# A change to a kernel

A Trainium2 kernel in raw Bass. Each change is traced through the code before it is run; then its result is given, and at the end why.

## The inputs

From the reference program:

~~~python
kernel_name = 'mk_audio_tower_d1_tok_audfeat4096_r4_644864'
~~~

The reference program's inputs, by name, type and shape:

~~~text
x: float32 [16, 64, 2048]
L0_tok_conv_in_w: float32 [128, 64, 7]
L0_tok_dw_w: float32 [128, 1, 5]
L0_tok_dw_b: float32 [128]
L0_tok_pw_w: float32 [128, 128, 1]
L0_tok_gn1_w: float32 [128]
L0_tok_gn1_b: float32 [128]
L0_tok_gn2_w: float32 [128]
L0_tok_gn2_b: float32 [128]
L0_attn_w_qa: float32 [1024, 384]
L0_attn_g_qa: float32 [384]
L0_attn_w_qb: float32 [384, 6144]
L0_attn_w_kva: float32 [1024, 192]
L0_attn_g_kva: float32 [128]
L0_attn_w_kvb: float32 [128, 8192]
L0_attn_w_o: float32 [4096, 1024]
L0_ffn_W_base: float32 [1024, 1024]
L0_ffn_b_base: float32 [1024]
L0_ffn_W_router: float32 [8, 1024]
L0_ffn_A: float32 [8, 16, 1024]
L0_ffn_B: float32 [8, 1024, 16]
~~~

## The kernel

This version passes the check below. Parts that the changes do not touch are left out, as marked.

~~~python
from contextlib import ExitStack
import concourse.bass as bass
from concourse import mybir
F32 = mybir.dt.float32
F16 = mybir.dt.float16
I32 = mybir.dt.int32
ALU = mybir.AluOpType
ACT = mybir.ActivationFunctionType
AX = mybir.AxisListType
B, CI, T, CH = 16, 64, 2048, 128
TAPS, PAD, DW_TAPS, DW_PAD = 7, 3, 5, 2
XW = T + 2 * PAD
PAIRS = (TAPS + 1) // 2
D = T // 2
P = 128
KT = D // P
QR, KVR, RD, NH = 384, 128, 64, 32
# ... lines 18 to 20 left out
CHUNK = 512
HEADS = 4
# ... lines 23 to 26 left out
RAW_Q, RAW_K, RAW_V, RAW_O, RAW_R = 0, QR, QR + P, QR + 2 * P, QR + 2 * P + D
RAW = RAW_R + QT * RD
NE, RANK = 8, 16
HA = NE * RANK + NE
# ... lines 31 to 51 left out
def wait_apart(eng, passed, *waits):
    for sem, value in waits:
        eng.wait_ge(sem, value)
    eng.sem_inc(passed, 1)
class Chain:
    def __init__(self, eng, sem, batch, per, passed=None):
        self.eng, self.sem, self.base, self.per, self.n = eng, sem, batch * per, per, 0
        self.passed = passed
    def __call__(self, ins, apart=True):
        self.n += 1
        assert self.n <= self.per
        ins.then_inc(self.sem, 1)
        if self.n < self.per and apart:
            if self.passed:
                wait_apart(self.eng, self.passed, (self.sem, self.base + self.n))
            else:
                self.eng.wait_ge(self.sem, self.base + self.n)
def rsqrt_by_power(pool, link, y, v, power, t):
    link(pool.tensor_tensor(y, v, power, ALU.pow))
    link(pool.tensor_tensor(t, y, y, ALU.mult))
    link(pool.tensor_tensor(t, t, v, ALU.mult))
# ... lines 73 to 79 stand in the diff
            return ctx.enter_context(nc.sbuf_tensor(name, shape, dt))
        def pb(name):
            return ctx.enter_context(nc.psum_tensor(name, [P, CHUNK], F32))
        def sem(name):
            return ctx.enter_context(nc.semaphore(name))
        x_f = keep["wide0"]
        x_h = [keep["wide1"][:, :].bitcast(F16)[:, i * XW:(i + 1) * XW] for i in range(2)]
        x_l = [sb(f"x_l{i}", [P, XW], F16) for i in range(2)]
        y1 = [sb(f"y1_{i}", [P, T]) for i in range(2)]
        g1 = sb("g1", [P, T + 2 * DW_PAD])
        dw = sb("dw", [P, D])
        hid = sb("hid", [P, D])
        hid2 = sb("hid_hl", [P, 2 * D], F16)
        ht = sb("ht", [P, 2 * KT, P], F16)
        q_g, k_g = sb("q_g", [P, QR]), sb("k_g", [P, KVR])
        kr_a, kr_b, kr2 = sb("kr_a", [P, RD]), sb("kr_b", [P, RD]), sb("kr2", [P, 2 * RD])
        lat2 = sb("lat2", [P, 2, QR + 2 * RD], F16)
        bn1, bn2, bn3 = sb("bn1", [P, 4, 6]), sb("bn2", [P, 2, 6]), sb("bn3", [P, 2, 6])
        st = sb("st", [P, 4])
        s = sb("s", [P, 4])
        half = sb("half", [P, 2])
        msq, gv, gy, yg, gt, c12 = (sb(n, [P, w]) for n, w in (
            ("msq", 2), ("gv", 2), ("gy", 2), ("yg", 2), ("gt", 2), ("c12", 4)))
        st3 = sb("st3", [P, 2])
# ... lines 104 to 113 stand in the diff
        w_hi, w_lo = {n: sem(f"{n}_hi") for n in ("wc", "wqk")}, {n: sem(f"{n}_lo") for n in ("wc", "wqk")}
        quarter = KT * (QR + KVR + RD) // 4
        QUARTERS = [slice(k * quarter, (k + 1) * quarter) for k in range(4)]
        (pool_passed, dve_passed, sp_passed, zeroed, zeroed_x, head_loaded, head_hi, head_lo, x_loaded, x_hi,
         x_lo, conv_done, y1_copied, bn1_done, st1_ready, st2_ready, stat_done, s_copied, gn_step, gelu1_done,
         dw_step, pw_scaled, pw_done, bn2_done, gelu2_done, bn3_step, ln_step, hid_done, hid_hi, hid_lo,
         hid_turned, proj_done, ss_done, rms_step, rinv_done, q_taken, kr_step, lat_hi, lat_lo, kc_hi, kc_lo,
         lat_turned, kc_turned) = (sem(n) for n in (
             "pool_passed dve_passed tsp_passed zeroed zeroed_x head_loaded head_hi head_lo x_loaded x_hi "
             "x_lo conv_done y1_copied bn1_done st1_ready st2_ready stat_done s_copied gn_step gelu1_done "
             "dw_step pw_scaled pw_done bn2_done gelu2_done bn3_step ln_step hid_done hid_hi hid_lo "
             "hid_turned proj_done ss_done rms_step rinv_done q_taken kr_step lat_hi lat_lo kc_hi kc_lo "
             "lat_turned kc_turned").split())
        ZEROED = 5
        GN_STEPS, LN_STEPS, RMS_STEPS, KR_STEPS = 11, 8, 7, 5
        params, gains, resid = keep["params"], keep["gains"], keep["resid"]
        lat, kc = keep["lat"], keep["kc"]
        cos, sin = keep["consts"][:, P:P + RD], keep["consts"][:, P + RD:P + 2 * RD]
        wc_h = keep["wc_h"][:, :].rearrange("p (m c) -> p m c", m=PAIRS)
        wc_l = keep["wc_l"][:, :].rearrange("p (m c) -> p m c", m=PAIRS)
        wqk_h = keep["wqk_h"][:, :].rearrange("p (k n) -> p k n", k=KT)
        wqk_l = keep["wqk_l"][:, :].rearrange("p (k n) -> p k n", k=KT)
        GN1 = 6
        UN = 1.0 / (LN_S * AW_S)
        HEAD = 2 * CHUNK + 8
        lags = list(range(AHEAD, TAIL + 1))
        block = ctx.enter_context(nc.Block())
        def need(eng, sem, value, most):
            value = min(value, most)
            if value > 0:
                eng.wait_ge(sem, value)
        @block.sync
        def _(sp):
            def load(b, lo, hi, done):
                xs = x_d[b:b + 1, :, :].rearrange("a c t -> (a c) t")
                for rows, pad in ((slice(0, CI), PAD), (slice(CI, P), PAD - 1)):
                    at = slice(max(lo - pad, 0), min(hi - pad, T))
                    sp.dma_start(x_f[rows, at.start + pad:at.stop + pad], xs[:, at]).then_inc(done, 16)
            def body(i, p, ok):
                if ok(PROJ):
                    b = i - PROJ
                    sp.wait_ge(hid_lo, b + 1)
                    need(sp, proj_done, b, B)
# ... lines 157 to 161 left out
                if ok(TAIL):
                    b = i - TAIL
# ... lines 164 to 169 left out
                if i == B - 2:
                    sp.wait_ge(x_hi, B)
                    sp.wait_ge(x_lo, B)
                    sp.dma_start(keep["wide0"][:, 0:RAW], heads_d[0, :, :]).then_inc(raw_loaded[0], 16)
                if i == B:
                    sp.wait_ge(conv_done, 4 * B)
                    sp.dma_start(keep["wide1"][:, 0:RAW], heads_d[1, :, :]).then_inc(raw_loaded[1], 16)
# ... lines 177 to 180 left out
            sp.dma_start(keep["params"][:, :], params_d).then_inc(w_loaded["params"], 16)
            sp.dma_start(raw["pw"], pw_d).then_inc(w_loaded["pw"], 16)
            sp.dma_start(raw["wqk"], wqk_d).then_inc(w_loaded["wqk"], 16)
            sp.dma_start(keep["consts"][:, :], consts_d).then_inc(w_loaded["consts"], 16)
            sp.dma_start(keep["gains"][:, :], rows_d.partition_broadcast(P)).then_inc(w_loaded["gains"], 16)
            pipeline(sp, body, -1, lags, TAIL)
# ... lines 187 to 189 left out
        def _(act):
            scales = {"wc": CW_S, "wqk": AW_S}
            def weights_high(n, at=slice(None)):
                act.wait_ge(w_loaded[n], 16)
                act.activation(keep[f"{n}_h"][:, at], raw[n][:, at], ACT.Copy, scale=scales[n]
                               ).then_inc(w_hi[n], 1)
            def x_high(b):
                p = b % 2
                at = slice(None)
                if b == 0:
                    act.wait_ge(head_loaded, 32)
                    act.activation(x_h[0][:, 0:HEAD], x_f[:, 0:HEAD], ACT.Copy).then_inc(head_hi, 1)
                    weights_high("wc")
                    at = slice(HEAD, XW)
                act.wait_ge(x_loaded, b * 32 + 32)
                need(act, conv_done, b * 4 - 4, 4 * B)
                act.activation(x_h[p][:, at], x_f[:, at], ACT.Copy).then_inc(x_hi, 1)
            def copy_y1(i, p, c):
# ... lines 208 to 214 stand in the diff
            def squares(b):
                act.wait_ge(proj_done, b + 1)
                need(act, rms_step, b * RMS_STEPS, B * RMS_STEPS)
                need(act, ss_done, b * 2, 2 * B)
                act.activation(junk[:, :], q_ps[:, 0:QR], ACT.Square, scale=UN * QR ** -0.5,
                               accum_out=ss[:, 0:1]).then_inc(ss_done, 1)
                act.wait_ge(ss_done, b * 2 + 1)
                act.activation(junk[:, 0:KVR], kv_ps[:, 0:KVR], ACT.Square, scale=UN * KVR ** -0.5,
                               accum_out=ss[:, 1:2]).then_inc(ss_done, 1)
            def body(i, p, ok):
                if ok(PROJ):
                    b = i - PROJ
                    act.wait_ge(ln_step, b * LN_STEPS + LN_STEPS)
                    need(act, hid_lo, b, B)
                    act.activation(hid[:, :], resid[:, b * D:(b + 1) * D], ACT.Identity, bias=lc[:, 0:1],
                                   scale=ly[:, 0:1]).then_inc(hid_done, 1)
                    act.wait_ge(hid_done, b + 1)
                    need(act, hid_turned, b * 16, B * 16)
                    act.activation(hid2[:, 0:D], hid[:, :], ACT.Copy, scale=LN_S).then_inc(hid_hi, 1)
                if ok(TAIL) and i - TAIL + PROJ >= B:
                    squares(i - TAIL)
                if i == 0:
                    act.wait_ge(w_loaded["pw"], 16)
# ... lines 238 to 265 stand in the diff
                    b = i - TAIL
                    act.wait_ge(rinv_done, b + 1)
                    act.wait_ge(kr_step, b * KR_STEPS + KR_STEPS)
                    need(act, lat_turned, b * 16, B * 16)
                    act.activation(lat2[:, 0, 0:QR], q_g[:, :], ACT.Copy, scale=rinv[:, 0:1]).then_inc(lat_hi, 1)
                    act.activation(lat2[:, 0, QR:], kr2[:, :], ACT.Copy, scale=QC_S).then_inc(lat_hi, 1)
                    act.activation(kc[:, b * 2 * P:b * 2 * P + P], k_g[:, :], ACT.Copy, scale=rinv[:, 1:2]
                                   ).then_inc(kc_hi, 1)
                if ok(PROJ) and i < B:
                    squares(i - PROJ)
            act.wait_ge(zeroed, ZEROED)
            pipeline(act, body, -1, lags, TAIL)
        @block.gpsimd
        def _(pool):
            pool.memset(g1[:, 0:DW_PAD], 0.0).then_inc(zeroed, 1)
            pool.memset(g1[:, DW_PAD + T:], 0.0).then_inc(zeroed, 1)
            pool.memset(st[:, :], 1.0).then_inc(zeroed, 1)
            pool.memset(half[:, :], -0.5).then_inc(zeroed, 1)
            pool.memset(keep["mean_mat"][:, :], 1.0 / P).then_inc(zeroed, 1)
            def x_low(b):
                wait_apart(pool, pool_passed, (x_hi, b + 1))
                p = b % 2
                pool.tensor_tensor(x_l[p][:, :], x_f[:, :], x_h[p][:, :], ALU.subtract).then_inc(x_lo, 1)
            def group_norms(i):
# ... lines 290 to 296 stand in the diff
                mean, sq = s[:, 0:4:2], s[:, 1:4:2]
                scale, bias = c12[:, 0:4:2], c12[:, 1:4:2]
                link(pool.tensor_tensor(msq[:, :], mean, mean, ALU.mult))
                link(pool.tensor_tensor(msq[:, :], sq, msq[:, :], ALU.subtract))
                link(pool.tensor_scalar(gv[:, :], msq[:, :], 0.0, GN_EPS * GN_SCALE ** 2, ALU.max, ALU.add))
                link(pool.tensor_tensor(gy[:, :], gv[:, :], half[:, :], ALU.pow))
                link(pool.tensor_tensor(yg[:, :], gy[:, :], params[:, GN1:GN1 + 4:2], ALU.mult), apart=False)
                link(pool.tensor_tensor(gt[:, :], gy[:, :], gy[:, :], ALU.mult))
                link(pool.tensor_tensor(gt[:, :], gt[:, :], gv[:, :], ALU.mult))
                link(pool.tensor_scalar(gt[:, :], gt[:, :], -0.5, 1.5, ALU.mult, ALU.add))
                link(pool.tensor_tensor(scale, yg[:, :], gt[:, :], ALU.mult))
                link(pool.tensor_tensor(msq[:, :], mean, scale, ALU.mult))
                link(pool.tensor_tensor(bias, params[:, GN1 + 1:GN1 + 4:2], msq[:, :], ALU.subtract))
                assert link.n == GN_STEPS
            def latent_scales(b):
                waits = [(ss_done, b * 2 + 2)]
                if b >= 1:
                    waits.append((rinv_done, b))
                wait_apart(pool, pool_passed, *waits)
                link = Chain(pool, rms_step, b, RMS_STEPS, pool_passed)
# ... lines 317 to 321 left out
                link(pool.tensor_tensor(nrm[:, :], rv[:, :], rt[:, :], ALU.mult))
                link(pool.tensor_scalar(nrm[:, :], nrm[:, :], LN_S * AW_S / QC_S, RMS_EPS * LN_S * AW_S / QC_S,
                                        ALU.mult, ALU.add))
                assert link.n == RMS_STEPS
            def layer_norm(b):
                waits = [(bn3_step, b * 3 + 3)]
                if b >= 1:
                    waits.append((hid_done, b))
                wait_apart(pool, pool_passed, *waits)
                link = Chain(pool, ln_step, b, LN_STEPS, pool_passed)
                link(pool.tensor_scalar(lv[:, :], st3[:, 1:2], LN_EPS, None, ALU.add))
                link(pool.tensor_tensor(ly[:, :], lv[:, :], half[:, 0:1], ALU.pow))
                link(pool.tensor_scalar(lm[:, :], st3[:, 0:1], -1.0, None, ALU.mult), apart=False)
                link(pool.tensor_tensor(lt[:, :], ly[:, :], ly[:, :], ALU.mult))
                link(pool.tensor_tensor(lt[:, :], lt[:, :], lv[:, :], ALU.mult))
                link(pool.tensor_scalar(lt[:, :], lt[:, :], -0.5, 1.5, ALU.mult, ALU.add))
                link(pool.tensor_tensor(ly[:, :], ly[:, :], lt[:, :], ALU.mult))
                link(pool.tensor_tensor(lc[:, :], lm[:, :], ly[:, :], ALU.mult))
                assert link.n == LN_STEPS
# ... lines 341 to 352 stand in the diff
        @block.vector
        def _(dve):
            dve.memset(x_f[:, 0:PAD], 0.0).then_inc(zeroed_x, 1)
            dve.memset(x_f[:, PAD - 1 + T:], 0.0).then_inc(zeroed_x, 1)
            def low(out, src, scale, high, done):
                dve.scalar_tensor_tensor(out=out, in0=src, scalar=scale, in1=high, op0=ALU.mult,
                                         op1=ALU.subtract).then_inc(done, 1)
            def weights_low(n, scale, at=slice(None), part=0):
                dve.wait_ge(w_hi[n], part + 1)
                low(keep[f"{n}_l"][:, at], raw[n][:, at], scale, keep[f"{n}_h"][:, at], w_lo[n])
            def stats1(i, p, c):
                dve.wait_ge(y1_copied, i * 4 + (c + 1))
                dve.bn_stats(bn1[:, c, :], y1[p][:, c * CHUNK:(c + 1) * CHUNK]).then_inc(bn1_done, 1)
                if i == 1:
                    weights_low("wqk", AW_S, QUARTERS[c], c)
            def mean_and_square(ready, b, out, bn):
                link = Chain(dve, ready, b, 2)
                link(dve.bn_aggr(out, bn))
                link(dve.scalar_tensor_tensor(out=out[:, 1:2], in0=out[:, 0:1], scalar=out[:, 0:1],
                                              in1=out[:, 1:2], op0=ALU.mult, op1=ALU.add))
            def tap(b, k):
                dve.wait_ge(dw_step, b * DW_TAPS + k)
                dve.scalar_tensor_tensor(out=dw[:, :], in0=g1[:, k:k + 2 * D - 1:2],
                                         scalar=params[:, k:k + 1], in1=dw[:, :],
                                         op0=ALU.mult, op1=ALU.add).then_inc(dw_step, 1)
            def hid_low(b):
                dve.wait_ge(hid_hi, b + 1)
                need(dve, hid_turned, b * 16, B * 16)
                low(hid2[:, D:2 * D], hid[:, :], LN_S, hid2[:, 0:D], hid_lo)
            def take_latents(b):
# ... lines 383 to 385 left out
                for out, src, table in ((kr_a[:, :], kv_ps[:, KVR:KVR + RD], cos),
                                        (kr_b[:, 0:HR], kv_ps[:, KVR + HR:KVR + RD], sin[:, 0:HR]),
                                        (kr_b[:, HR:RD], kv_ps[:, KVR:KVR + HR], sin[:, HR:RD])):
                    dve.scalar_tensor_tensor(out=out, in0=src, scalar=KR, in1=table, op0=ALU.mult,
                                             op1=ALU.mult).then_inc(kr_step, 1)
                need(dve, lat_lo, b * 2, 2 * B)
                need(dve, kc_lo, b, B)
                dve.tensor_tensor(q_g[:, :], q_ps[:, 0:QR], gains[:, 0:QR], ALU.mult).then_inc(q_taken, 1)
                dve.tensor_tensor(k_g[:, :], kv_ps[:, 0:KVR], gains[:, QR:QR + KVR], ALU.mult
                                  ).then_inc(q_taken, 1)
            def add_rotary(b):
                dve.wait_ge(kr_step, b * KR_STEPS + 3)
                for hf in range(2):
                    dve.tensor_tensor(kr2[:, hf * RD:(hf + 1) * RD], kr_a[:, :], kr_b[:, :], ALU.add
                                      ).then_inc(kr_step, 1)
            def latents_low(b):
                dve.wait_ge(lat_hi, b * 2 + 2)
                dve.wait_ge(kc_hi, b + 1)
                low(lat2[:, 1, 0:QR], q_g[:, :], rinv[:, 0:1], lat2[:, 0, 0:QR], lat_lo)
                low(lat2[:, 1, QR:], kr2[:, :], QC_S, lat2[:, 0, QR:], lat_lo)
                at = b * 2 * P
                low(kc[:, at + P:at + 2 * P], k_g[:, :], rinv[:, 1:2], kc[:, at:at + P], kc_lo)
            def body(i, p, ok):
                if i == -1:
                    dve.wait_ge(head_hi, 1)
                    dve.tensor_tensor(x_l[0][:, 0:HEAD], x_f[:, 0:HEAD], x_h[0][:, 0:HEAD], ALU.subtract
                                      ).then_inc(head_lo, 1)
                    weights_low("wc", CW_S)
                    dve.wait_ge(x_hi, 1)
                    dve.tensor_tensor(x_l[0][:, HEAD:], x_f[:, HEAD:], x_h[0][:, HEAD:], ALU.subtract
                                      ).then_inc(x_lo, 1)
                if i == 2:
                    for n in ("consts", "gains"):
                        dve.wait_ge(w_loaded[n], 16)
# ... lines 420 to 447 stand in the diff
                    for hf in range(2):
                        dve.bn_stats(bn3[:, hf, :], resid[:, b * D + hf * CHUNK:b * D + (hf + 1) * CHUNK]
                                     ).then_inc(bn3_step, 1)
                    waits = [(bn3_step, b * 3 + 2)]
                    if b >= 1:
# ... lines 453 to 472 stand in the diff
            dve.wait_ge(w_loaded["params"], 16)
            pipeline(dve, body, -1, lags, TAIL)
        @block.tensor
        def _(pe):
            def conv(i, p, c):
                if i == 0 and c < 2:
# ... lines 479 to 485 stand in the diff
                        if i == 0 and c < 2:
                            pe.wait_ge(head_lo, 1)
                        else:
# ... lines 489 to 503 stand in the diff
                need(pe, kr_step, b * KR_STEPS - 2, KR_STEPS * B)
                pe.wait_ge(hid_turned, b * 16 + 16)
                for k in range(KT):
                    for n, (h, w) in enumerate(((0, wqk_h), (0, wqk_l), (KT, wqk_h))):
                        lhs = ht[:, h + k, :]
                        first, end = k == 0 and n == 0, k == KT - 1 and n == 2
                        pe.matmul(q_ps[:, 0:QR], lhs, w[:, k, 0:QR], start=first, stop=end)
                        last = pe.matmul(kv_ps[:, 0:KVR + RD], lhs, w[:, k, QR:QR + KVR + RD],
                                         start=first, stop=end)
                last.then_inc(proj_done, 1)
            def body(i, p, ok):
                if i == 1:
                    pe.wait_ge(zeroed, ZEROED)
                    pe.wait_ge(pw_scaled, 1)
                if i == 3:
                    pe.wait_ge(w_lo["wqk"], 4)
                if ok(0):
                    conv(i, p, 0)
                if ok(MID) or ok(HID):
# ... lines 523 to 538 stand in the diff
    if isinstance(value, int):
        return value
    register = eng.alloc_register(None)
    eng.reg_mov(register, value)
    return eng.snap(register, min_val=0, max_val=most)
class Round:
    def __init__(self, eng, t, parity=None):
        self.eng, self.t, self.known, self.kept = eng, t, isinstance(t, int), {}
        self.parity = t % 2 if self.known else parity
    def held(self, name, value, most):
        if name not in self.kept:
            self.kept[name] = fresh(self.eng, value, most)
        return self.kept[name]
    @property
    def slot(self):
# ... lines 554 to 564 left out
    def half(self):
        if self.parity is not None:
            return self.parity * (HEADS * CHUNK)
        return self.held("half", (self.t % 2) * (HEADS * CHUNK), HEADS * CHUNK)
# ... lines 569 to 571 left out
def attention_phase(nc, keep, raw_loaded, heads_d):
    with ExitStack() as ctx:
        def sb(name, shape, dt=F32):
            return ctx.enter_context(nc.sbuf_tensor(name, shape, dt))
        def pb(name, dt=F32):
            return ctx.enter_context(nc.psum_tensor(name, [P, CHUNK], dt))
        def sem(name):
            return ctx.enter_context(nc.semaphore(name))
        raws = [keep["wide0"], keep["wide1"]]
        wp_h, wp_l = sb("wp_h", [P, 2, QT, HEADS, P], F16), sb("wp_l", [P, 2, QT, HEADS, P], F16)
        wr_h, wr_l = sb("wr_h", [P, 2, QT, HEADS * RD], F16), sb("wr_l", [P, 2, QT, HEADS * RD], F16)
        m_h, m_l = sb("m_h", [P, 2 * HEADS * D], F16), sb("m_l", [P, 2 * HEADS * D], F16)
        qp_h, qp_l = sb("qp_h", [P, 2 * HEADS * CHUNK], F16), sb("qp_l", [P, 2 * HEADS * CHUNK], F16)
# ... lines 585 to 588 left out
        halves = sb("halves", [P, 2 * CHUNK], F16)
        p_h, p_l = halves[:, 0:CHUNK], halves[:, CHUNK:2 * CHUNK]
# ... lines 591 to 593 left out
        qp_ps, prod_ps, rope_ps = pb("qp_ps"), pb("prod_ps"), pb("rope_ps")
        s_ps, av_ps, out_ps = pb("s_ps"), pb("av_ps"), [pb("out_ps0"), pb("out_ps1")]
# ... lines 596 to 602 left out
        resid = keep["resid"]
        cos, sin = keep["consts"][:, P:P + RD], keep["consts"][:, P + RD:P + 2 * RD]
        lat, kc = keep["lat"], keep["kc"]
        qct_h, qct_l = lat[:, 0:QT, :], lat[:, QT + 1:2 * QT + 1, :]
        kr_h, kr_l, kct_h, kct_l = (lat[:, n, :] for n in (QT, 2 * QT + 1, 2 * QT + 2, 2 * QT + 3))
        EXP_SCALE = QK ** -0.5 / (QP_S * KC_S)
# ... lines 609 to 640 left out
        def _(act):
            def high(out, src, scale, done):
                act.activation(out, src, ACT.Copy, scale=scale).then_inc(done, 1)
            def prod_high(h, p, sd, k, part, bank, fresh):
# ... lines 645 to 652 left out
                else:
                    if not fresh:
                        act.wait_ge(out_done, h * 8 - 31)
                    high(m_h[:, bass.ds((sd * HEADS + k) * D + (part - 1) * CHUNK, CHUNK)], bank[:, :],
                         M_S, prod_hi)
            def query_high(r, j, bank=qp_ps):
# ... lines 659 to 661 left out
                high(qp_h[:, bass.ds(r.half + j * CHUNK, CHUNK)], bank[:, :],
# ... lines 663 to 680 left out
            def body(before, now, after, more):
# ... lines 682 to 685 left out
                for j in range(QUAD):
# ... lines 687 to 690 left out
                    for h in range(HEADS):
                        act.activation(prob[:, h, :], s_ps[:, h * P:(h + 1) * P], ACT.Exp,
                                       bias=nmx[:, h:h + 1], scale=EXP_SCALE,
# ... lines 694 to 710 left out
        def _(dve):
            def low(out, src, scale, high, done):
                dve.scalar_tensor_tensor(out=out, in0=src, scalar=scale, in1=high, op0=ALU.mult,
                                         op1=ALU.subtract).then_inc(done, 1)
            def prod_low(h, p, sd, k, part, bank):
# ... lines 716 to 726 left out
                else:
                    at = bass.ds((sd * HEADS + k) * D + (part - 1) * CHUNK, CHUNK)
                    low(m_l[:, at], bank[:, :], M_S, m_h[:, at], prod_lo)
            def query_low(r, j, bank=qp_ps):
                dve.wait_ge(qp_hi, r.slot + (j + 1))
                at = bass.ds(r.half + j * CHUNK, CHUNK)
# ... lines 733 to 752 left out
            def add_out(r, j, hf):
                dve.wait_ge(out_done, r.slot * 2 + (j * 2 + hf + 1))
                at = bass.ds(r.tok * (D // P) + (j * D + hf * CHUNK), CHUNK)
                dve.scalar_tensor_tensor(out=resid[:, at], in0=out_ps[hf][:, :], scalar=1.0 / (O_S * M_S),
                                         in1=resid[:, at], op0=ALU.mult, op1=ALU.add).then_inc(out_added, 1)
# ... lines 758 to 764 left out
            def body(before, now, after, more):
                for j in range(QUAD):
# ... lines 767 to 777 left out
                    dve.reciprocal(rrec[:, :], rsum[:, :]).then_inc(norm_step, 1)
# ... lines 779 to 799 left out
                if not after:
                    for hf in range(2):
                        add_out(now, QUAD - 1, hf)
# ... lines 803 to 805 left out
        def _(pe):
            def products(h, p, part, bank, free):
# ... lines 808 to 812 left out
                if part == 0:
                    for k in range(QT):
                        last = pe.matmul(bank[:, k * P:(k + 1) * P], raw[:, RAW_Q + k * P:RAW_Q + (k + 1) * P],
                                         raw[:, RAW_K:RAW_K + P], start=True, stop=True)
                else:
                    at = RAW_O + (part - 1) * CHUNK
                    last = pe.matmul(bank[:, :], raw[:, RAW_V:RAW_V + P], raw[:, at:at + CHUNK],
                                     start=True, stop=True)
                last.then_inc(prod_done, 1)
            def queries(r, j, bank=qp_ps, free=0):
# ... lines 823 to 827 left out
                for w, q in ((wp_h, qct_h), (wp_l, qct_h), (wp_h, qct_l)):
                    for k in range(QT):
                        last = pe.matmul(bank[:, :],
                                         w[:, bass.ds(side, 1), k, j, :].rearrange("p a n -> p (a n)"),
                                         q[:, k, bass.ds(tok, CHUNK)], start=n == 0, stop=n == 3 * QT - 1)
                        n += 1
                last.then_inc(qp_done, 1)
            def rope(r, j):
# ... lines 836 to 841 left out
                for q, w in ((qct_h, wr_h), (qct_h, wr_l), (qct_l, wr_h)):
                    for k in range(QT):
                        last = pe.matmul(rope_ps[:, 0:HEADS * RD], q[:, k, bass.ds(tok + j * P, P)],
# ... lines 845 to 847 left out
                last.then_inc(rope_done, 1)
            def score_operands(r, j):
                keys = bass.ds(fresh(pe, r.tok, TOK - QUAD * P) + j * P, P)
                half = fresh(pe, r.half, HEADS * CHUNK)
                q = [bass.ds(half + (j * P + h * CHUNK), P) for h in range(HEADS)]
# ... lines 853 to 858 left out
            def scores(r, j, operands):
# ... lines 860 to 870 left out
                for h in range(HEADS):
                    pe.matmul(out[h], zt[:, h, :], rope_h, start=False, stop=False)
                    last = pe.matmul(out[h], zt[:, h, :], rope_l, start=False, stop=h == HEADS - 1)
                last.then_inc(s_done, 1)
            def outputs(r, j):
# ... lines 876 to 879 left out
                for hf in range(2):
                    if not r.known or r.t or j:
                        pe.wait_ge(out_added, r.slot * 2 + (j * 2 + hf - 1))
                    for h in range(HEADS):
                        at = bass.ds(side * (HEADS * D) + (h * D + hf * CHUNK), CHUNK)
                        pe.matmul(out_ps[hf][:, :], ot_h[:, h, :], m_h[:, at], start=h == 0, stop=False)
                        pe.matmul(out_ps[hf][:, :], ot_h[:, h, :], m_l[:, at], start=False, stop=False)
                        last = pe.matmul(out_ps[hf][:, :], ot_l[:, h, :], m_h[:, at], start=False,
                                         stop=h == HEADS - 1)
                    last.then_inc(out_done, 1)
# ... lines 890 to 928 left out
def ffn_phase(nc, keep, wb_d, ha_d, lb_d, bias_d, out_d):
    with ExitStack() as ctx:
        def sb(name, shape, dt=F32):
            return ctx.enter_context(nc.sbuf_tensor(name, shape, dt))
        def pb(name):
            return ctx.enter_context(nc.psum_tensor(name, [P, CHUNK], F32))
        def sem(name):
            return ctx.enter_context(nc.semaphore(name))
        stage = sb("stage", [P, KT, D])
        raw_ha, raw_lb = sb("raw_ha", [P, KT * HA]), sb("raw_lb", [P, D])
        wb_h, wb_l = sb("wb_h", [P, KT, D], F16), sb("wb_l", [P, KT, D], F16)
        ha_h, ha_l = sb("ha_h", [P, KT, HA], F16), sb("ha_l", [P, KT, HA], F16)
        lb_h, lb_l = sb("lb_h", [P, D], F16), sb("lb_l", [P, D], F16)
        bias = sb("bias", [P, D])
        hid = sb("hid2", [P, D])
        hid_h, hid_l = sb("hid_h", [P, D], F16), sb("hid_l", [P, D], F16)
        ht_h = [sb(f"fht_h{i}", [P, KT, P], F16) for i in range(2)]
        ht_l = [sb(f"fht_l{i}", [P, KT, P], F16) for i in range(2)]
        result = [sb(f"result{i}", [P, D]) for i in range(2)]
        bn, st, cf, v = sb("fbn", [P, 2, 6]), sb("fst", [P, 2]), sb("fcf", [P, 2]), sb("fv", [P, 3])
# ... lines 949 to 957 left out
        ha_ps, hwt_ps = pb("ha_ps"), pb("hwt_ps")
        out_ps = [[pb(f"fout{i}{j}") for j in range(2)] for i in range(2)]
        (pool_passed, dve_passed, filled, powered, ln_step, coef, hid_done, biased, hid_hi, hid_lo, hi_turned, lo_turned, sp_passed, ha_done, route_step, ex_done, hw_done,
# ... lines 961 to 970 left out
        resid, ident = keep["resid"], keep["consts"][:, 0:P]
# ... lines 972 to 974 left out
        def _(sp):
            sp.dma_start(raw_ha[:, :], ha_d).then_inc(small_loaded[0], 16)
            for k in range(KT):
                sp.dma_start(stage[:, k, :], wb_d[:, k, :]).then_inc(stage_loaded[k], 16)
                if k == 3:
                    sp.dma_start(bias[:, :], bias_d.partition_broadcast(P)).then_inc(small_loaded[2], 16)
# ... lines 981 to 1002 left out
        def _(act):
            act.wait_ge(small_loaded[0], 16)
            act.activation(ha_h[:, :, :].rearrange("p k n -> p (k n)"), raw_ha[:, :], ACT.Copy, scale=AW_S
                           ).then_inc(small_hi, 1)
            def split_weights(tiles):
                for k in tiles:
                    act.wait_ge(stage_loaded[k], 16)
                    act.activation(wb_h[:, k, :], stage[:, k, :], ACT.Copy, scale=AW_S).then_inc(split_hi, 1)
            def body(i, p, ok):
                if ok(0):
                    act.wait_ge(route_step, i * ROUTE + 3)
                    act.activation(ex[:, :], logits[:, 0:NE], ACT.Exp, bias=nbest[:, 0:1], scale=UN
                                   ).then_inc(ex_done, 1)
                if ok(-1):
# ... lines 1017 to 1019 left out
                    act.activation(hid[:, :], resid[:, bass.ds((i + 1) * D, D)], ACT.Identity,
                                   bias=cf[:, 1:2], scale=cf[:, 0:1]).then_inc(hid_done, 1)
# ... lines 1022 to 1024 left out
                    act.activation(hid_h[:, :], hid[:, :], ACT.Copy, scale=LN_S).then_inc(hid_hi, 1)
                if ok(0):
# ... lines 1027 to 1029 left out
                    act.activation(hwt_h[:, :], hwt_ps[:, 0:P], ACT.Copy, scale=HW_S * UN).then_inc(hwt_hi, 1)
                if isinstance(i, int) and i == -1:
                    split_weights(range(EARLY, KT))
                    act.wait_ge(small_loaded[1], 16)
                    act.activation(lb_h[:, :], raw_lb[:, :], ACT.Copy, scale=LB_S).then_inc(small_hi, 1)
# ... lines 1035 to 1037 left out
        def _(pool):
            def body(i, p, ok):
                later = not isinstance(i, int)
                if ok(0):
                    wait_apart(pool, pool_passed, (ln_step, i * 3 + 3))
                    link = Chain(pool, coef, i, COEF, pool_passed)
                    link(pool.tensor_scalar(v[:, 0:1], st[:, 1:2], LN_EPS, None, ALU.add))
                    rsqrt_by_power(pool, link, cf[:, 0:1], v[:, 0:1], power[:, :], v[:, 1:2])
                    link(pool.tensor_scalar(v[:, 2:3], st[:, 0:1], -1.0, None, ALU.mult))
# ... lines 1047 to 1050 left out
                    at = bass.ds(i * D, D)
                    pool.tensor_tensor(resid[:, at], resid[:, at], bias[:, :], ALU.add).then_inc(biased, 1)
# ... lines 1053 to 1056 left out
        def _(dve):
            def low(out, src, scale, high, done):
                dve.scalar_tensor_tensor(out=out, in0=src, scalar=scale, in1=high, op0=ALU.mult,
# ... lines 1060 to 1071 left out
            def body(i, p, ok):
                later = not isinstance(i, int)
                if ok(-2):
                    if later or i >= -1:
                        dve.wait_ge(coef, (i + 2) * COEF)
                    for hf in range(2):
                        dve.bn_stats(bn[:, hf, :], resid[:, bass.ds((i + 2) * D + hf * CHUNK, CHUNK)]
                                     ).then_inc(ln_step, 1)
                    wait_apart(dve, dve_passed, (ln_step, (i + 2) * 3 + 2))
                    dve.bn_aggr(st[:, :], bn[:, :, :]).then_inc(ln_step, 1)
# ... lines 1082 to 1086 left out
                if ok(0):
# ... lines 1088 to 1090 left out
                    link = Chain(dve, route_step, i, ROUTE, dve_passed)
# ... lines 1092 to 1100 left out
                    link(dve.reciprocal(wrec[:, :], wsum[:, :]))
# ... lines 1102 to 1117 left out
                if ok(0):
# ... lines 1119 to 1121 left out
                    for hf in range(2):
                        dve.wait_ge(out_done, i * 2 + hf + 1)
                        dve.scalar_tensor_tensor(out=result[p][:, hf * CHUNK:(hf + 1) * CHUNK],
                                                 in0=out_ps[p][hf][:, :], scalar=UN,
                                                 in1=resid[:, bass.ds(i * D + hf * CHUNK, CHUNK)],
# ... lines 1127 to 1132 left out
        def _(pe):
            def body(i, p, ok):
                later = not isinstance(i, int)
                if ok(0):
# ... lines 1137 to 1141 left out
                    for k in range(KT):
                        for h, w in ((ht_h, ha_h), (ht_h, ha_l), (ht_l, ha_h)):
                            last = pe.matmul(ha_ps[:, 0:HA], h[p][:, k, :], w[:, k, :],
                                             start=n == 0, stop=n == 3 * KT - 1)
                            n += 1
                    last.then_inc(ha_done, 1)
                    if later or i >= 2:
                        pe.wait_ge(result_done, i * 2 - 2)
                    def base(hf, tiles):
                        for k in tiles:
                            if not later and i == 0 and hf == 0:
                                pe.wait_ge(split_lo, k + 1)
                            for n, (h, w) in enumerate(((ht_h, wb_h), (ht_h, wb_l), (ht_l, wb_h))):
                                pe.matmul(out_ps[p][hf][:, :], h[p][:, k, :],
                                          w[:, k, hf * CHUNK:(hf + 1) * CHUNK],
# ... lines 1157 to 1163 left out
                if ok(0):
# ... lines 1165 to 1167 left out
                    for hf in range(2):
                        sl = slice(hf * CHUNK, (hf + 1) * CHUNK)
                        pe.matmul(out_ps[p][hf][:, :], hwt_h[:, :], lb_h[:, sl], start=False, stop=False)
                        pe.matmul(out_ps[p][hf][:, :], hwt_h[:, :], lb_l[:, sl], start=False, stop=False)
                        pe.matmul(out_ps[p][hf][:, :], hwt_l[:, :], lb_h[:, sl], start=False, stop=True
# ... lines 1173 to 1175 left out
def build(nc, x_d, wc_d, pw_d, wqk_d, rows_d, params_d, consts_d, heads_d, wb_d, ha_d, lb_d, bias_d, out_d):
    nc.disable_value_cache = True
    with ExitStack() as whole:
        def make(ctx, shapes):
            return {n: ctx.enter_context(nc.sbuf_tensor(n, list(s), dt)) for n, s, dt in shapes}
        keep = make(whole, [("resid", (P, B * D), F32), ("consts", (P, P + 2 * RD), F32),
                            ("mean_mat", (P, P), F32)])
        with ExitStack() as first_two:
            keep.update(make(first_two, [("lat", (P, 2 * (QT + 1) + 2, TOK), F16), ("kc", (P, 2 * TOK), F16)]))
            keep.update(make(first_two, [(f"wide{i}", (P, XW), F32) for i in range(2)]))
            raw_loaded = [first_two.enter_context(nc.semaphore(f"raw_loaded{i}")) for i in range(2)]
            with ExitStack() as first:
                keep.update(make(first, [
                    ("params", (P, 10), F32), ("gains", (P, QR + KVR), F32),
                    ("wc_h", (P, PAIRS * CH), F16), ("wc_l", (P, PAIRS * CH), F16),
                    ("pw", (P, CH), F32),
                    ("wqk_h", (P, KT * (QR + KVR + RD)), F16), ("wqk_l", (P, KT * (QR + KVR + RD)), F16)]))
                token_phase(nc, keep, raw_loaded, x_d, wc_d, wqk_d, pw_d, rows_d, params_d, consts_d, heads_d)
            nc.disable_value_cache = False
            attention_phase(nc, keep, raw_loaded, heads_d)
            nc.disable_value_cache = True
        ffn_phase(nc, keep, wb_d, ha_d, lb_d, bias_d, out_d)
# ... lines 1198 to 1202 left out
def kernel(**inputs):
# ... lines 1204 to 1211 left out
    params = np.concatenate([a["tok_dw_w"][:, 0, :], np.stack([a[f"tok_{n}"] for n in (
# ... lines 1213 to 1215 left out
    heads = np.concatenate([
        wqb[:, :, 0:P].transpose(1, 2, 0),
        wkv[:, :, 0].transpose(1, 2, 0), wkv[:, :, 1].transpose(1, 2, 0),
        a["attn_w_o"].reshape(NH, P, D),
        wqb[:, :, P:].reshape(QT, P, NH, RD).transpose(2, 1, 0, 3).reshape(NH, P, QT * RD)], axis=2)
    ha = np.concatenate([a["ffn_A"].reshape(NE * RANK, D), a["ffn_W_router"]], axis=0)
    arrays = {
        "x": a["x"], "wc": wc, "pw": a["tok_pw_w"][:, :, 0].T, "wqk": wqk,
        "rows": np.concatenate([a["attn_g_qa"], a["attn_g_kva"]]), "params": params,
        "consts": np.concatenate([np.eye(P, dtype=np.float32), rotary_tables(np)], axis=1),
        "heads": heads, "wb": a["ffn_W_base"].T.reshape(KT, P, D).transpose(1, 0, 2),
        "ha": ha.T.reshape(KT, P, HA).transpose(1, 0, 2).reshape(P, KT * HA),
        "lb": a["ffn_B"].transpose(0, 2, 1).reshape(NE * RANK, D), "bias": a["ffn_b_base"],
# ... lines 1229 to 1233 left out
    args.append(nc.dram_tensor("tower_out", (B, CH, D), F32, kind="ExternalOutput").ap())
# ... lines 1235 to 1237 left out
~~~

## The check

Each version is built for the chip and then run in the instruction-level simulator with its race detector on. The run must end, and the outputs must be finite and agree with the reference within bounds. A version can fail by a data race, a semaphore race, a deadlock, NaN or inf, wrong values, a read of memory that it has not written, or a refusal by the build. The simulator fills memory that was never written with NaN and refuses most reads of bytes that still belong to an earlier tile. The race detector takes semaphore waits and drains, with what follows from them, as order. Queue order serves between TensorE's matmuls and transposes, except in the row-tile case below; on another engine it does not order a compute instruction's write after an earlier compute instruction's read, whatever the distance. It also counts as data races, when nothing orders them, two engines on one PSUM bank and 32-partition quadrant, reads included; two matmuls from different row tiles of one tiling mode into one bank and quadrant; and two Pool instructions in which different Q7 cores both read or both write the same 16 partitions, the cores being counted from each operand's start partition. A wait on an engine's compute instruction covers its earlier compute instructions. Most reads of SBUF or PSUM bytes last written under another tensor's name are refused, padding included.

## Change 1, to the kernel above

~~~diff
--- before.py
+++ after.py
@@ -73,7 +73,7 @@
     link(pool.tensor_scalar(t, t, -0.5, 1.5, ALU.mult, ALU.add))
     link(pool.tensor_tensor(y, y, t, ALU.mult))
 def token_phase(nc, keep, raw_loaded, x_d, wc_d, wqk_d, pw_d, rows_d, params_d, consts_d, heads_d):
-    AHEAD, MID, HID, PROJ, TAIL = -1, 1, 2, 3, 4
+    AHEAD, MID, PW, HID, PROJ, TAIL = -1, 1, 2, 3, 4, 5
     LAST = B - 1
     with ExitStack() as ctx:
         def sb(name, shape, dt=F32):
@@ -104,10 +104,10 @@
         lv, ly, lt, lc, lm = (sb(n, [P, 1]) for n in ("lv", "ly", "lt", "lc", "lm"))
         junk = sb("junk", [P, QR], F16)
         ss, rv, ry, rt, nrm, rinv = (sb(n, [P, 2]) for n in ("ss", "rv", "ry", "rt", "nrm", "rinv"))
-        conv_ps = [pb("conv_ps0"), pb("conv_ps1"), pb("conv_ps2")]
-        stat_ps = pb("stat_ps")
-        pw_ps = [pb("pw_ps0"), pb("pw_ps1")]
+        conv_ps = [pb("conv_ps0"), pb("conv_ps1")]
+        pw_ps = [[pb(f"pw_ps{b}{hf}") for hf in range(2)] for b in range(2)]
         q_ps, kv_ps = pb("q_ps"), pb("kv_ps")
+        stat_ps = conv_ps[1][:, 0:4]
         raw = {n: keep["resid"][:, (B - 6) * D + at:(B - 6) * D + at + width] for n, at, width in (
             ("wc", 0, PAIRS * CH), ("pw", PAIRS * CH, CH), ("wqk", PAIRS * CH + CH, KT * (QR + KVR + RD)))}
         w_loaded = {n: sem(f"{n}_loaded") for n in ("wc", "pw", "wqk", "consts", "params", "gains")}
@@ -208,7 +208,7 @@
                 act.wait_ge(conv_done, i * 4 + (c + 1))
                 if c == 0:
                     need(act, gelu1_done, i - 1, B)
-                act.activation(y1[p][:, c * CHUNK:(c + 1) * CHUNK], conv_ps[(i * 4 + c) % 3][:, :], ACT.Copy
+                act.activation(y1[p][:, c * CHUNK:(c + 1) * CHUNK], conv_ps[(i * 4 + c) % 2][:, :], ACT.Copy
                                ).then_inc(y1_copied, 1)
                 if i == 1:
                     weights_high("wqk", QUARTERS[c])
@@ -238,28 +238,27 @@
                     act.activation(keep["pw"][:, :], raw["pw"], ACT.Copy, scale=GN_SCALE).then_inc(pw_scaled, 1)
                 if ok(0):
                     copy_y1(i, p, 0)
-                if ok(AHEAD):
-                    x_high(i - AHEAD)
-                if ok(0):
                     copy_y1(i, p, 1)
-                if ok(MID):
-                    act.wait_ge(gn_step, i * GN_STEPS)
-                    need(act, dw_step, (i - MID) * DW_TAPS, B * DW_TAPS)
-                    act.activation(g1[:, DW_PAD:DW_PAD + T], y1[1 - p][:, :], ACT.Gelu, bias=c12[:, 1:2],
-                                   scale=c12[:, 0:1]).then_inc(gelu1_done, 1)
-                    b = i - MID
-                    act.wait_ge(gelu1_done, b + 1)
-                    need(act, pw_done, b * 2, 2 * B)
-                    act.activation(dw[:, :], g1[:, 0:2 * D:2], ACT.Identity, bias=params[:, 5:6],
-                                   scale=params[:, 0:1]).then_inc(dw_step, 1)
-                if ok(0):
                     copy_y1(i, p, 2)
                 if ok(HID):
                     b = i - HID
                     act.wait_ge(gn_step, i * GN_STEPS)
                     for hf in range(2):
-                        act.activation(resid[:, b * D + hf * CHUNK:b * D + (hf + 1) * CHUNK], pw_ps[hf][:, :],
-                                       ACT.Gelu, bias=c12[:, 3:4], scale=c12[:, 2:3]).then_inc(gelu2_done, 1)
+                        act.activation(resid[:, b * D + hf * CHUNK:b * D + (hf + 1) * CHUNK],
+                                       pw_ps[b % 2][hf][:, :], ACT.Gelu, bias=c12[:, 3:4], scale=c12[:, 2:3]
+                                       ).then_inc(gelu2_done, 1)
+                if ok(MID):
+                    b = i - MID
+                    act.wait_ge(gn_step, i * GN_STEPS)
+                    need(act, dw_step, b * DW_TAPS, B * DW_TAPS)
+                    act.activation(g1[:, DW_PAD:DW_PAD + T], y1[1 - p][:, :], ACT.Gelu, bias=c12[:, 1:2],
+                                   scale=c12[:, 0:1]).then_inc(gelu1_done, 1)
+                    act.wait_ge(gelu1_done, b + 1)
+                    need(act, pw_done, b * 2, 2 * B)
+                    act.activation(dw[:, :], g1[:, 0:2 * D:2], ACT.Identity, bias=params[:, 5:6],
+                                   scale=params[:, 0:1]).then_inc(dw_step, 1)
+                if ok(AHEAD):
+                    x_high(i - AHEAD)
                 if ok(0):
                     copy_y1(i, p, 3)
                 if ok(TAIL):
@@ -290,7 +289,7 @@
                 waits = [(s_copied, i)]
                 if i >= 2:
                     waits.append((gelu1_done, min(i - MID, B)))
-                if i >= 3:
+                if i > HID:
                     waits.append((gelu2_done, i * 2 - 2 * HID))
                 wait_apart(pool, pool_passed, *waits)
                 link = Chain(pool, gn_step, i - 1, GN_STEPS, pool_passed)
@@ -341,12 +340,12 @@
             def body(i, p, ok):
                 if ok(MID) or ok(HID):
                     group_norms(i)
-                if ok(AHEAD) and i >= 0:
-                    x_low(i - AHEAD)
                 if ok(TAIL):
                     latent_scales(i - TAIL)
                 if ok(HID):
                     layer_norm(i - HID)
+                if ok(AHEAD) and i >= 0:
+                    x_low(i - AHEAD)
             pool.wait_ge(zeroed, ZEROED)
             pool.wait_ge(w_loaded["params"], 16)
             pipeline(pool, body, -1, lags, TAIL)
@@ -420,28 +419,24 @@
                 if ok(MID) or ok(HID):
                     dve.wait_ge(stat_done, i)
                     need(dve, gn_step, (i - 1) * GN_STEPS, (LAST + HID) * GN_STEPS)
-                    dve.tensor_copy(s[:, :], stat_ps[:, 0:4]).then_inc(s_copied, 1)
-                if ok(PROJ) and i >= B:
+                    dve.tensor_copy(s[:, :], stat_ps).then_inc(s_copied, 1)
+                if ok(PROJ):
                     hid_low(i - PROJ)
                 if ok(TAIL):
                     take_latents(i - TAIL)
                 if ok(0):
                     stats1(i, p, 0)
-                if ok(PROJ) and i < B:
-                    hid_low(i - PROJ)
                 if ok(TAIL):
                     add_rotary(i - TAIL)
                 if ok(0):
                     stats1(i, p, 1)
-                for k in range(1, DW_TAPS):
-                    if ok(MID):
-                        tap(i - MID, k)
-                    if ok(TAIL) and k == 2:
-                        dve.wait_ge(rms_step, (i - TAIL) * RMS_STEPS + RMS_STEPS)
-                        dve.reciprocal(rinv[:, :], nrm[:, :]).then_inc(rinv_done, 1)
-                if ok(0):
-                    stats1(i, p, 2)
-                    stats1(i, p, 3)
+                if ok(PW):
+                    b = i - PW
+                    for hf in range(2):
+                        dve.wait_ge(pw_done, b * 2 + (hf + 1))
+                        dve.bn_stats(bn2[:, hf, :], pw_ps[b % 2][hf][:, :]).then_inc(bn2_done, 1)
+                    wait_apart(dve, dve_passed, (bn2_done, b * 2 + 2), (stat_done, i))
+                    mean_and_square(st2_ready, b, st[:, 2:4], bn2[:, :, :])
                 if ok(HID):
                     b = i - HID
                     dve.wait_ge(gelu2_done, b * 2 + 2)
@@ -453,20 +448,21 @@
                         waits.append((ln_step, b * LN_STEPS))
                     wait_apart(dve, dve_passed, *waits)
                     dve.bn_aggr(st3[:, :], bn3[:, :, :]).then_inc(bn3_step, 1)
+                if ok(0):
+                    stats1(i, p, 2)
+                if ok(TAIL):
+                    dve.wait_ge(rms_step, (i - TAIL) * RMS_STEPS + RMS_STEPS)
+                    dve.reciprocal(rinv[:, :], nrm[:, :]).then_inc(rinv_done, 1)
                 if ok(MID):
-                    b = i - MID
-                    for hf in range(2):
-                        dve.wait_ge(pw_done, b * 2 + (hf + 1))
-                        dve.bn_stats(bn2[:, hf, :], pw_ps[hf][:, :]).then_inc(bn2_done, 1)
-                if ok(0):
+                    for k in range(1, DW_TAPS):
+                        tap(i - MID, k)
+                if ok(0):
+                    stats1(i, p, 3)
                     waits = [(bn1_done, i * 4 + 4)]
                     if i >= 1:
                         waits.append((stat_done, i))
                     wait_apart(dve, dve_passed, *waits)
                     mean_and_square(st1_ready, i, st[:, 0:2], bn1[:, :, :])
-                if ok(MID):
-                    wait_apart(dve, dve_passed, (bn2_done, b * 2 + 2), (stat_done, i))
-                    mean_and_square(st2_ready, b, st[:, 2:4], bn2[:, :, :])
                 if ok(TAIL):
                     latents_low(i - TAIL)
             dve.wait_ge(zeroed, ZEROED)
@@ -479,7 +475,9 @@
                     pe.wait_ge(head_hi, 1)
                 else:
                     pe.wait_ge(x_hi, i + 1)
-                need(pe, y1_copied, i * 4 + (c - 2), 4 * B)
+                need(pe, y1_copied, i * 4 + (c - 1), 4 * B)
+                if c == 1:
+                    need(pe, s_copied, i, LAST + HID)
                 n = 0
                 for w, x in ((wc_h, x_h), (wc_l, x_h), (wc_h, x_l)):
                     if x is x_l:
@@ -489,15 +487,15 @@
                             pe.wait_ge(x_lo, i + 1)
                     for m in range(PAIRS):
                         lo = c * CHUNK + 2 * m
-                        last = pe.matmul(conv_ps[(i * 4 + c) % 3][:, :], w[:, m, :], x[p][:, lo:lo + CHUNK],
+                        last = pe.matmul(conv_ps[(i * 4 + c) % 2][:, :], w[:, m, :], x[p][:, lo:lo + CHUNK],
                                          start=n == 0, stop=n == 3 * PAIRS - 1)
                         n += 1
                 last.then_inc(conv_done, 1)
             def pointwise(b):
                 pe.wait_ge(dw_step, b * DW_TAPS + DW_TAPS)
-                need(pe, gelu2_done, b * 2, 2 * B)
+                need(pe, gelu2_done, b * 2 - 2, 2 * B)
                 for hf in range(2):
-                    pe.matmul(pw_ps[hf][:, :], keep["pw"][:, :], dw[:, hf * CHUNK:(hf + 1) * CHUNK],
+                    pe.matmul(pw_ps[b % 2][hf][:, :], keep["pw"][:, :], dw[:, hf * CHUNK:(hf + 1) * CHUNK],
                               start=True, stop=True).then_inc(pw_done, 1)
             def project(b):
                 need(pe, q_taken, b * 2, 2 * B)
@@ -523,16 +521,17 @@
                     need(pe, st1_ready, i * 2, 2 * B)
                     need(pe, st2_ready, (i - HID) * 2 + 2, 2 * B)
                     need(pe, s_copied, i - 1, LAST + HID)
-                    pe.matmul(stat_ps[:, 0:4], keep["mean_mat"][:, :], st[:, :], start=True, stop=True
+                    need(pe, y1_copied, i * 4, 4 * B)
+                    pe.matmul(stat_ps, keep["mean_mat"][:, :], st[:, :], start=True, stop=True
                               ).then_inc(stat_done, 1)
+                if ok(PW):
+                    pointwise(i - PW)
                 if ok(0):
                     conv(i, p, 1)
                     conv(i, p, 2)
                     conv(i, p, 3)
                 if ok(PROJ):
                     project(i - PROJ)
-                if ok(MID):
-                    pointwise(i - MID)
             pe.wait_ge(w_lo["wc"], 1)
             pipeline(pe, body, 0, lags, TAIL)
 def fresh(eng, value, most):
~~~

### Trace

1. Hunks in diff order.
 - Stage lags: new PW=2, and HID, PROJ, TAIL become 3, 4, 5. `lags` grows to -1..5.
 - PSUM: `conv_ps` 3→2 banks, `pw_ps` 2→4, `stat_ps` becomes columns 0:4 of `conv_ps[1]`.
 - ACT `copy_y1`: bank index %2.
 - ACT body: copies 0, 1, 2, then gelu2 (HID), gelu1 and dw (MID), `x_high`, copy 3.
 - Pool `group_norms`: the gelu2 wait starts at i > HID.
 - Pool body: `x_low` moves last.
 - DVE: `hid_low` moves early; bn2/st2 goes to lag PW before HID; the reciprocal and taps follow `stats1` 2; `stats1` 3 and st1 come near the end.
 - PE conv: waits `y1_copied` i*4+c-1, and `s_copied` i at c==1.
 - PE `pointwise`: `pw_ps[b%2]`, gelu2 wait b*2-2.
 - PE body: stat also waits `y1_copied` i*4; `pointwise(i-PW)` comes before conv 1.

2. PSUM space: 2 + 4 + q + kv = 8 banks of 2 KiB, exactly the eight banks a partition has. `stat_ps` is now an access pattern, and both users pass it whole. Names: ACT's MID defines its own `b`; DVE's PW and HID each define theirs; MID taps use `i - MID`. No stale name remains.

3. Conv banks. As 4i is even, conv(i,c) uses bank c%2. conv(i,0) follows conv(i-1,2), whose copy is number 4i-1; the wait is i*4+(0-1). conv(i,2) waits 4i+1 (copy 0), and conv(i,3) waits 4i+2 (copy 1). At i=0 the waits are -1, 0, 1, 2, so the first two are skipped on virgin banks. These reuses are covered.

4. Can stat clash in bank 1? Before stat(i) the bank held conv(i-1,3), read by ACT as copy 4i; `need(pe, y1_copied, i * 4, 4 * B)` covers that. After it, DVE reads with `tensor_copy(s, stat_ps)`, and conv(i,1) waits `s_copied` i. Stats run for i=1..18 (ok(MID) 1..16, ok(HID) 3..18), and LAST+HID=18. At i=17 and 18 no conv runs, and stat waits `s_copied` i-1 with y1_copied capped at 64. Stat's `start=True` clears the bank's written-bits, but no accumulation is open there: conv(i-1,3) is complete and conv(i,1) starts with `start=True`. PE's conv(i,0) is in bank 0 while DVE reads bank 1. No collision.

5. Statistics alignment. Stat at i needs st1 of i-1: `st1_ready` 2i, completed in DVE trip i-1. It needs st2 of i-3: threshold (i-3)*2+2. DVE at trip i-1 handles b=(i-1)-2=i-3, so it matches. At i=1, 2 the threshold is ≤0 and `st[:,2:4]` holds the memset 1.0: variance 0 plus epsilon, finite, and unused. Overwriting st2 at trip i waits `stat_done` i; the overwrite serves stat(i+1), with b=i-2=(i+1)-3. At i=17, b=15, read by stat(18), used by gelu2(15) at i=18. The alignment holds.

6. c12 and s. `gn_step` finishes at 11i, matching both ACT waits. Pool rewriting c12[2:4] at i=4 waits `gelu2_done` 2 (tile 0, done at trip 3); at i=18 it waits 30 (tiles 0..14). At i=3 no gelu2 has run. For gelu1, i-1 capped at 16 covers earlier readers. DVE rewrites s after `gn_step` (i-1)*11. Covered.

7. pw banks. pointwise(b) at trip b+2 reuses the bank of b-2. The wait b*2-2 means gelu2 through b-2, performed at ACT trip b+1. DVE's `bn_stats` on that bank preceded st2, then stat, s_copied and gn_step, so gelu2 and then PE follow it. During trip i ACT reads tile i-3 and DVE tile i-2: opposite parity, separate banks. No collision.

8. dw is still single. ACT at trip i writes dw for b=i-1 after `pw_done` 2(i-1), which is pointwise(i-2) in PE trip i. That PE step waits `dw_step` (i-2)*5+5, from the taps of DVE trip i-1. Does ACT waiting on PE make a ring? pointwise precedes conv 1, and ACT first does copies 0, 1, 2. Those need conv 1 and 2, which need `s_copied` i, stat(i) and trip i-1 work. No ring there.

9. Other waits in a middle trip. Pool: gn ← s_copied; latent_scales(i-5) ← squares from ACT trip i-1 and rinv of i-1; layer_norm(i-3) ← bn3 ← gelu2 ← gn_step i; then x_low(i+1) ← x_high(i+1). DVE: hid_low(i-4) ← ACT's first block ← ln_step of pool trip i-1; PW ← pw_done before conv 1; reciprocal ← rms_step before layer_norm; taps ← ACT dw; stats1 3 ← copy 3; latents_low ← ACT TAIL ← rinv of this trip, already issued. PE project(i-4) ← hid_turned ← hid_lo, and q_taken of take_latents(i-5) in DVE trip i. Each arrow goes to an earlier place; no cycle in the printed lines.

10. Last trips. squares(i-4) at i<16 covers b 0..11; `i - TAIL + PROJ >= B` begins at i=17 with b=12, ending at i=20 with 15. None is missed or repeated. project(13) at i=17 waits take_latents(12) in DVE trip 17, fed by squares(12) at the start of ACT trip 17.

11. Same-engine write after read, since moved blocks might lose order. bn1 and bn2: the Chain waits for `bn_aggr` before its second link. bn3: pool's layer_norm waited the old bn3_step before issuing the next gn_step, and DVE waits gelu2_done, which follows it. y1[p]: `need(act, gelu1_done, i - 1, B)` covers ACT's read of tile i-2. g1: `dw_step` b*5 covers the ACT read and the taps. Pool's msq: s_copied i follows DVE's gn_step wait. q_g, k_g, kr2 and rinv: take_latents waits lat_lo and kc_lo. Covered.

12. Inputs. x_high(i+1) waits conv_done 4i, the last reader of x_h of the same parity; x_low inherits that through x_hi. The x load lines on SP are left out; the printed `x_hi, B` wait at i=14 matches x_high(15) in ACT trip 14. Raw weights in resid tiles 10..15 are consumed by trip 1, long before gelu2 writes tile 10 at trip 13.

13. The riskiest access is stat in bank 1 between conv(i-1,3) and conv(i,1); the `y1_copied` i*4 and `s_copied` i waits close it. The forecast is a pass, with the left-out SP and take_latents lines as the remaining doubt.

Verdict before the run: it passes the check (chance of passing: 88 in 100).

### Result

The version passed the check. It also gave the right result on a Trainium2 chip.

## Why change 1 passed

A near version failed with a data race:

~~~text
PsumBankConflict: PSUM bank conflict (core 0): PE WRITE(kv_ps) and the earlier Activation READ(kv_ps) both use PSUM bank 7, partitions 0-31, and nothing orders them: the earlier instruction is Activation instruction #49 and engine PE is only synchronized with Activation instructions through #47.
Prior Instruction I-352 : ACT Activation wait:S[ss_done]>=1 out=[dt.float16@junk_set:[[384, 128], [1, 128]], dt.float32@ss_set+1:[[2, 128], [1, 1]]] in=[dt.float32@kv_ps_set:[[512, 128], [1, 128]], 0, 0.0000013486991523486091, 0] func=ActivationFunctionType.Square  update:S[ss_done]++1
[cut]
~~~

From that version to this one:

~~~diff
--- before.py
+++ after.py
@@ -108,5 +108,5 @@
         pw_ps = [[pb(f"pw_ps{b}{hf}") for hf in range(2)] for b in range(2)]
         q_ps, kv_ps = pb("q_ps"), pb("kv_ps")
-        stat_ps = kv_ps[:, CHUNK - 4:CHUNK]
+        stat_ps = conv_ps[1][:, 0:4]
         raw = {n: keep["resid"][:, (B - 6) * D + at:(B - 6) * D + at + width] for n, at, width in (
             ("wc", 0, PAIRS * CH), ("pw", PAIRS * CH, CH), ("wqk", PAIRS * CH + CH, KT * (QR + KVR + RD)))}
@@ -477,4 +477,6 @@
                     pe.wait_ge(x_hi, i + 1)
                 need(pe, y1_copied, i * 4 + (c - 1), 4 * B)
+                if c == 1:
+                    need(pe, s_copied, i, LAST + HID)
                 n = 0
                 for w, x in ((wc_h, x_h), (wc_l, x_h), (wc_h, x_l)):
@@ -520,4 +522,5 @@
                     need(pe, st2_ready, (i - HID) * 2 + 2, 2 * B)
                     need(pe, s_copied, i - 1, LAST + HID)
+                    need(pe, y1_copied, i * 4, 4 * B)
                     pe.matmul(stat_ps, keep["mean_mat"][:, :], st[:, :], start=True, stop=True
                               ).then_inc(stat_done, 1)
~~~

It holds because the statistics tile sits in a bank whose other users already synchronise with PE. `stat_ps = conv_ps[1][:, 0:4]` shares its bank with conv(i-1,3) before and conv(i,1) after. The earlier ACT reader is copy number 4i, covered by `need(pe, y1_copied, i * 4, 4 * B)`. This is also implied by `st1_ready` 2i, since stats1(i-1,3) waited the same count. The later clash, conv(i,1) against DVE's `tensor_copy(s[:, :], stat_ps)`, is closed only by `need(pe, s_copied, i, LAST + HID)`: the printed `y1_copied` wait there is 4i, which says nothing of that copy.

The near version placed the tile at `kv_ps[:, CHUNK - 4:CHUNK]`. For i < B, ACT's `squares` reads `kv_ps` at the end of its trip, after copy 3. No wait of the stat matmul reaches that read. The message shows it: `Activation READ(kv_ps)`, bank 7, instruction #49, PE synchronised only through #47. The columns are disjoint (0 to 127 against the last four), so the bank rule decides, stated by the check and by the Trainium skill's PSUM page. The PE instruction is cut; likely it is stat(5) against squares(0).

The trace in hindsight. The forecast was right. Step 4 decided it: it named the readers on both sides of the statistics write and the waits that cover them, 4i for the copy before and `s_copied` i for the copy after. The `y1_copied` wait it credits is sound but already implied by `st1_ready`; the `s_copied` wait is not implied. Recounted: eight banks, stats at trips 1 to 18, squares 0 to 11 then 12 to 15, gelu2 on tile 10 at trip 13. Step 9's path through `hid_turned`, step 10's "fed by squares(12)" and step 12's x loads rest partly on left-out lines. The run settles the doubts of step 13 about SP and `take_latents`.

To carry over. When a small PSUM tile moves into a bank that other work uses, list every other engine's access to that whole bank before and after the new write and read, disjoint columns included, and find the wait that orders each pair.
